# A change to a kernel

A Trainium2 kernel in raw Bass. Each change is traced through the code before it is run; then its result is given, and at the end why.

## The inputs

From the reference program:

~~~python
kernel_name = 'mk_seq_postln_d2_jaxref_r8_f47c53'
~~~

The reference program's inputs, by name, type and shape:

~~~text
L0_attn_x: float32 [8, 1024, 128]
L0_attn_proj_local: float32 [128, 128]
L0_attn_proj_global: float32 [128, 128]
L0_attn_Wl_in: float32 [384, 128]
L0_attn_bl_in: float32 [384]
L0_attn_Wl_out: float32 [128, 128]
L0_attn_bl_out: float32 [128]
L0_attn_Wg_in: float32 [384, 128]
L0_attn_bg_in: float32 [384]
L0_attn_Wg_out: float32 [128, 128]
L0_attn_bg_out: float32 [128]
L0_attn_fusion_w: float32 [2]
L0_attn_ln_gamma: float32 [128]
L0_attn_ln_beta: float32 [128]
L0_ffn_W_r: float32 [128, 128]
L0_ffn_W_k: float32 [128, 128]
L0_ffn_W_v: float32 [128, 128]
L0_ffn_mu_r: float32 [128]
L0_ffn_mu_k: float32 [128]
L1_attn_Wq: float32 [128, 128]
L1_attn_bq: float32 [128]
L1_attn_Wk: float32 [128, 128]
L1_attn_bk: float32 [128]
L1_attn_Wv: float32 [128, 128]
L1_attn_bv: float32 [128]
L1_attn_Wo: float32 [128, 128]
L1_attn_bo: float32 [128]
L1_ffn_w1_w: float32 [512, 128]
L1_ffn_w1_s: float32 [512]
L1_ffn_w2_w: float32 [512, 128]
L1_ffn_w2_s: float32 [512]
L1_ffn_h1_w: float32 [512, 512]
L1_ffn_h1_s: float32 [512]
L1_ffn_h2_w: float32 [512, 512]
L1_ffn_h2_s: float32 [512]
L1_ffn_w3_w: float32 [128, 512]
L1_ffn_w3_s: float32 [128]
~~~

## The kernel

This version passes the check below. Parts that the changes do not touch are left out, as marked.

~~~python
from contextlib import ExitStack
import numpy as np
import concourse.bass as bass
from concourse import mybir
F32 = mybir.dt.float32
BF16 = mybir.dt.bfloat16
F16 = mybir.dt.float16
I32 = mybir.dt.int32
F32R = mybir.dt.float32r
ALU = mybir.AluOpType
ACT = mybir.ActivationFunctionType
AX = mybir.AxisListType
P = 128
BATCH, SEQ = 8, 1024
TILES = BATCH * SEQ // P
UNITS = 2 * TILES
PER_BATCH = SEQ // P
HEADS, HD = 16, 8
RING = 4
J = 4
G = HEADS // J
HIDDEN = 512
HC = HIDDEN // P
GT = 4
GROUPS = TILES // GT
NE = HD + 1
EPS = 1e-5
EPS_LINEAR = 1e-6
VP = 3
NV = VP * HD + 1
SHIFT = 4.875
SPLIT = [(0, 6), (6, 11), (11, 16)]
W4_UP, W4_H1 = 0, 2 * HIDDEN
W4_H2 = W4_H1 + HC * HIDDEN
W4_DOWN = W4_H2 + HC * HIDDEN
W4_END = W4_DOWN + HC * P
C_ID, C_UT, C_LT, C_ONE, C_TRI = 0, P, 2 * P, 3 * P, 4 * P
C_MQ = C_TRI + P
C_MK = C_MQ + J
C_MM = C_MK + G
C_END = C_MM + HEADS
# ... lines 42 to 55 left out
def wait(eng, sem, value):
    if not isinstance(value, int) or value > 0:
        eng.wait_ge(sem, value)
class Chain:
    def __init__(self, eng, sem):
        self.eng, self.sem, self.base, self.k, self.past = eng, sem, 0, 0, 0
    def __call__(self, ins):
        self.k += 1
        ins.then_inc(self.sem, 1)
        self.eng.wait_ge(self.sem, self.past + (self.base + self.k))
    def before(self, passed, links):
        self.base, self.k = self.base + self.k, 0
        self.past = passed * links
    def after(self, passes, links):
        assert self.k == links, (self.k, links)
        self.base, self.k, self.past = self.base + links * passes, 0, 0
def there(t, count=TILES):
    return not isinstance(t, int) or 0 <= t < count
def windows(eng, steps, chain=None, links=0):
    for w in (-1, 0, 1):
        steps(w, w % 2)
    with eng.Fori(1, TILES // 2 - 1) as n:
        if chain:
            chain.before(n - 1, links)
        steps(2 * n, 0)
        steps(2 * n + 1, 1)
    if chain:
        chain.after(TILES // 2 - 2, links)
    for w in range(TILES - 2, TILES + 2):
        steps(w, w % 2)
def tile_of(X, t):
    return X[:, bass.ds(t, 1), :].rearrange("p a n -> p (a n)")
def build(nc, a, out):
    with ExitStack() as ctx:
        def sb(name, shape, dt=F32):
            return ctx.enter_context(nc.sbuf_tensor(name, shape, dt))
        def sem(name):
            return ctx.enter_context(nc.semaphore(name))
        psum = [ctx.enter_context(nc.psum_tensor(f"bank{i}", [P, 512], F32)) for i in range(8)]
        X = sb("X", [P, TILES, P])
        cst = sb("cst", [P, C_END])
        ident = cst[:, C_ID:C_ID + P]
        upper = cst[:, C_UT:C_UT + P]
        lower = cst[:, C_LT:C_LT + P]
        ones = cst[:, C_ONE:C_ONE + P]
# ... lines 101 to 105 left out
        loads = []
        def load(name, shape, src):
            t = sb(name, shape)
            loads.append((t[:], src))
            return t
# ... lines 111 to 122 left out
        wvT = load("wvT", [P, P], a["wvT"])
        mu = load("mu", [P, 2], a["mu"])
        wqkvT = sb("wqkvT", [P, 3, P])
        bqkv = sb("bqkv", [P, 3, P])
        for i, n in enumerate("qkv"):
            loads.append((wqkvT[:, i, :], a[f"lw{n}T"]))
            loads.append((bqkv[:, i, :], a[f"lb{n}"].partition_broadcast(P)))
        woT = load("woT", [P, P], a["lwoT"])
        bo = load("bo", [P, P], a["lbo"].partition_broadcast(P))
        w4 = sb("w4", [P, W4_END])
        w4h = sb("w4h", [P, W4_END], F32R)
        w4l = sb("w4l", [P, W4_END], F32R)
        low_any = sb("low_any", [P, 1])
        low_count = sb("low_count", [1, 1])
        for n, at, rows in (("w1T", W4_UP, P), ("w2T", W4_UP + HIDDEN, P), ("h1T", W4_H1, HIDDEN), ("h2T", W4_H2, HIDDEN)):
            cols = slice(at, at + rows // P * HIDDEN)
            loads.append((w4[:, cols].rearrange("p (c n) -> p c n", n=HIDDEN), a[n].rearrange("(c p) n -> p c n", p=P)))
        loads.append((w4[:, W4_DOWN:W4_END].rearrange("p (c n) -> p c n", n=P), a["w3T"].rearrange("(c p) n -> p c n", p=P)))
        scol = load("scol", [P, 4, HC], a["scol"])
        s3 = load("s3", [P, P], a["w3_s"].partition_broadcast(P))
        weights_in, x_in, consts_ready = sem("weights_in"), sem("x_in"), sem("consts_ready")
        setup_pe, setup_act, setup_dve = sem("setup_pe"), sem("setup_act"), sem("setup_dve")
        w4_high, w4_ready = sem("w4_high"), sem("w4_ready")
        low_counted, low_known = sem("low_counted"), sem("low_known")
        dve_own, pool_own, act_own = sem("dve_own"), sem("pool_own"), sem("act_own")
        stored = sem("stored")
# ... lines 149 to 155 left out
        omu = sb("omu", [P, 2])
        halfs = sb("halfs", [P, 2, HC])
        fb1 = sb("fb1", [P, P])
        st6 = sb("st6", [P, GT, 6])
        rs = sb("rs", [P, GT])
        mvp = [sb(f"mvp{i}", [P, GT, 2]) for i in range(2)]
        xg = sb("xg", [P, GT * P])
        zt = [sb(f"zt{i}", [P, GT, P]) for i in range(2)]
        own_stage = ctx.enter_context(ExitStack())
        def st(name, shape, dt=F32):
            return own_stage.enter_context(nc.sbuf_tensor(name, shape, dt))
# ... lines 167 to 177 left out
        probs = st("probs", [P, 2, G, J * P])
# ... lines 179 to 201 left out
        z_ready, z_stats, x1_ready = sem("z_ready"), sem("z_stats"), sem("x1_ready")
        PJ, M, S, OB, TR, Y = psum[0], psum[1:3], psum[3:5], psum[5], psum[6], psum[7]
# ... lines 204 to 206 left out
        tmp = [st(f"tmp{i}", [P, GT * P]) for i in range(2)]
        ka = st("ka", [P, GT * P])
        th = st("th", [P, GT * P])
        f_xg, f_tr, f_xs, f_mix, f_k, f_ka, f_r, f_th, f_v, f_z, f_stats, x2_ready = map(sem, (
            "f_xg", "f_tr", "f_xs", "f_mix", "f_k", "f_ka", "f_r", "f_th", "f_v", "f_z", "f_stats", "x2_ready"))
        own_stage.close()
        xg3 = [st(f"xg3{i}", [P, P]) for i in range(2)]
        xT3 = st("xT3", [P, P])
        qkv3 = [st(f"qkv3{i}", [P, 3, P]) for i in range(2)]
        va3 = [st(f"va3{i}", [P, HEADS, NE]) for i in range(4)]
        mn3 = st("mn3", [P, 2, P])
        ex3 = st("ex3", [P, 2, P])
        phi = [st(f"phi{i}", [P, 2, P]) for i in range(4)]
        kv = [st(f"kv{i}", [P, HEADS, NE, HD]) for i in range(2)]
        prod = st("prod", [P, HEADS, NE, HD])
        num = st("num", [P, HEADS, NE])
        rec3 = st("rec3", [P, HEADS])
        den3 = st("den3", [P, HEADS])
        o3 = st("o3", [P, P])
        oT3 = st("oT3", [P, P])
        z3 = [st(f"z3{i}", [P, P]) for i in range(2)]
        (l_xg, l_tr, l_xT, l_qkv, l_bias, l_min, l_exp, l_phi, l_kv, l_cum, l_read, l_yread, l_o, l_oT, l_oTs,
         l_y, l_z, l_stats, x3_ready) = map(sem, (
            "l_xg", "l_tr", "l_xT", "l_qkv", "l_bias", "l_min", "l_exp", "l_phi", "l_kv", "l_cum", "l_read", "l_yread",
            "l_o", "l_oT", "l_oTs", "l_y", "l_z", "l_stats", "x3_ready"))
        own_stage.close()
        xTh = st("xTh", [P, GT * P], F32R)
        xTl = st("xTl", [P, GT * P], F32R)
# ... lines 235 to 246 left out
        def _(sp):
# ... lines 248 to 250 left out
            for b in range(BATCH):
                ts = slice(b * PER_BATCH, (b + 1) * PER_BATCH)
                sp.dma_start(X[:, ts, :], x_tok[:, ts, :]).then_inc(x_in, 16)
            with sp.Fori(1, TILES) as w:
                sp.wait_ge(qkv_done, 2 * w)
                sp.dma_start(xTw[:], xT_win[:, bass.ds(w, 1), :].rearrange("p a n -> p (a n)")).then_inc(xT_in, 16)
            with sp.Fori(0, GROUPS) as g:
                sp.wait_ge(x4_ready, g + 1)
                sp.dma_start(out_tok[:, bass.ds(g * GT, GT), :], X[:, bass.ds(g * GT, GT), :]).then_inc(stored, 16)
            sp.wait_ge(stored, 16 * GROUPS)
        @block.tensor
        def _(pe):
# ... lines 263 to 279 left out
            def turn_max(u, b):
                pe.wait_ge(max_ready, u + 1)
                wait(pe, onT_ready, u - 2)
                pe.transpose(TR[:].bitcast(BF16)[:, 0:P], mx[b][:], ident_b[:]).then_inc(mT_done, 1)
# ... lines 284 to 292 left out
            def values(u, b, g):
                if g == 0:
                    wait(pe, o_read, u)
                    pe.wait_ge(v_ready, u + 1)
                pe.wait_ge(high_ready, G * u + g + 1)
                pe.wait_ge(lo_ready[g // 2], 2 * u + g % 2 + 1)
                for j in range(J):
                    h = G * g + j
                    cols = slice(j * P, (j + 1) * P)
                    pe.matmul(OB[:, h * NV:(h + 1) * NV], prh[:, b, g, cols], vs[b][:, h, :], start=True, stop=False)
                    mm = pe.matmul(OB[:, h * NV:(h + 1) * NV], prl[:, b, g, cols], vs[b][:, h, :], start=False, stop=True)
                if g == G - 1:
                    mm.then_inc(o_done, 1)
            def turn_out(u, b):
                pe.wait_ge(on_ready, u + 1)
                pe.wait_ge(mxT_ready, u + 3 if there(u + 2, UNITS) else UNITS)
                wait(pe, onT_ready, u)
                pe.transpose(TR[:, 0:P], on[b][:], ident).then_inc(oT_done, 1)
# ... lines 311 to 346 left out
                        values(u, b, 0)
                        values(u, b, 1)
            windows(pe, steps)
            pe.wait_ge(w4_ready, W4_END // HIDDEN + 1)
            pe.matmul(psum[7][:, 0:1], ones, low_any[:], start=True, stop=True).then_inc(low_counted, 1)
            K2, R2, V2, T2 = psum[0:4]
            pe.wait_ge(x1_ready, TILES)
            def turn_x2(g):
                pe.wait_ge(f_xg, g + 1)
                wait(pe, f_xs, g)
                for t in range(GT):
                    mm = pe.transpose(T2[:, t * P:(t + 1) * P], xg[:, t * P:(t + 1) * P], ident)
                mm.then_inc(f_tr, 1)
            def shift_ffn(g, ahead=True):
                pe.wait_ge(f_mix, g + 1)
                wait(pe, f_ka, g)
                pe.matmul(K2[:], wkT[:], xmix[1][:], start=True, stop=True).then_inc(f_k, 1)
                wait(pe, f_th, g)
                for t in range(GT):
                    mm = pe.matmul(R2[:, t * P:(t + 1) * P], xmix[0][:, t * P:(t + 1) * P], wrT[:], start=True, stop=True)
                mm.then_inc(f_r, 1)
                if ahead:
                    turn_x2(g + 1)
                pe.wait_ge(f_ka, g + 1)
                wait(pe, f_z, g)
                for t in range(GT):
                    mm = pe.matmul(V2[:, t * P:(t + 1) * P], ka[:, t * P:(t + 1) * P], wvT[:], start=True, stop=True)
                mm.then_inc(f_v, 1)
# ... lines 375 to 377 left out
                shift_ffn(2 * n + 1)
            shift_ffn(GROUPS - 2)
            shift_ffn(GROUPS - 1, ahead=False)
            XT, QKV, SUMS, OT, Y3 = psum[0], psum[1], psum[2:5], psum[5], psum[6]
            pe.wait_ge(x2_ready, GROUPS)
            def turn_x3(t, k):
                pe.wait_ge(l_xg, t + 1)
                wait(pe, l_xT, t)
                pe.transpose(XT[:, 0:P], xg3[k % 2][:], ident).then_inc(l_tr, 1)
            def project3(t):
                pe.wait_ge(l_xT, t + 1)
                wait(pe, l_bias, t)
                pe.matmul(QKV[:, 0:3 * P], xT3[:], wqkvT[:].rearrange("p c n -> p (c n)"),
                          start=True, stop=True).then_inc(l_qkv, 1)
            def sums(t, k, part, matrix, start):
                lo, hi = SPLIT[part]
                return pe.matmul(SUMS[part][:, 0:(hi - lo) * NE * HD], matrix,
                                 kv[k % 2][:, lo:hi].rearrange("p h e d -> p (h e d)"),
                                 start=start, stop=True, skip_group_check=True)
            def upto(t, k, part):
                if part == 0:
                    pe.wait_ge(l_kv, t + 1)
                wait(pe, l_read, 3 * (t - 1) + part + 1)
                sums(t, k, part, upper, start=k == 0).then_inc(l_cum, 1)
            def behind(t, k, part):
                pe.wait_ge(l_read, 3 * t + part + 1)
                sums(t, k, part, lower, start=False)
            def turn_o3(t):
                pe.wait_ge(l_o, t + 1)
                wait(pe, l_oTs, t)
                pe.transpose(OT[:, 0:P], o3[:], ident).then_inc(l_oT, 1)
            def out_project3(t):
                pe.wait_ge(l_oTs, t + 1)
                wait(pe, l_yread, t)
                pe.matmul(Y3[:, 0:P], oT3[:], woT[:], start=True, stop=True).then_inc(l_y, 1)
            def batch3(n):
                for k in range(PER_BATCH):
                    t = PER_BATCH * n + k
                    if there(t + 2):
                        turn_x3(t + 2, k)
                    upto(t, k, 0)
                    upto(t, k, 1)
                    if there(t + 2):
                        project3(t + 2)
                    upto(t, k, 2)
                    if there(t - 1):
                        turn_o3(t - 1)
                    if k < PER_BATCH - 1:
                        for part in range(3):
                            behind(t, k, part)
                    if there(t - 1):
                        out_project3(t - 1)
# ... lines 430 to 441 left out
            def products(bank, pairs, parts, turned=False, ready=None):
                for c, (w, x) in enumerate(pairs):
                    if ready:
                        pe.wait_ge(ready[0], ready[1] + (c + 1))
                    for n, (i, j) in enumerate(parts):
                        ab = (x[j], w[i]) if turned else (w[i], x[j])
                        mm = pe.matmul(bank, *ab, start=c == 0 and n == 0, stop=c == len(pairs) - 1 and n == len(parts) - 1)
                return mm
# ... lines 450 to 512 left out
        def _(act):
            act.wait_ge(setup_dve, 1)
            act.activation(fsm[:, 4:6], fsm[:, 2:4], ACT.Exp).then_inc(setup_act, 1)
            def exp_scores(u, b, g):
                act.wait_ge(s_done, G * u + g + 1)
                act.activation(probs[:, b, g, :], S[g % 2][:], ACT.Exp).then_inc(probs_ready, 1)
                act.activation(prh[:, b, g, :], S[g % 2][:], ACT.Exp).then_inc(high_ready, 1)
            def read_out(u, b):
                act.wait_ge(oT_done, u + 1)
                act.activation(onT[b][:], TR[:, 0:P], ACT.Copy).then_inc(onT_ready, 1)
# ... lines 523 to 539 left out
                    if there(u, UNITS):
                        exp_scores(u, b, 3)
            windows(act, steps)
            def split_w4(c):
                cols = slice(c * HIDDEN, (c + 1) * HIDDEN)
                act.activation(w4h[:, cols], w4[:, cols], ACT.Copy).then_inc(w4_high, 1)
            for c in range(W4_END // HIDDEN):
                split_w4(c)
            K2, R2, T2 = psum[0], psum[1], psum[3]
            own = Chain(act, act_own)
            act.wait_ge(x1_ready, TILES)
            def stage_x(g, turned, ready):
                wait(act, turned, g)
                act.activation(xg[:].rearrange("p (t n) -> p t n", t=GT), X[:, bass.ds(GT * g, GT), :], ACT.Copy).then_inc(ready, 1)
            def read_xT2(g, h):
                act.wait_ge(f_tr, g + 1)
                wait(act, f_mix, g - 1)
                if h:
                    act.activation(xs[1][:, 0:1], xs[0][:, GT * P:GT * P + 1], ACT.Copy)
                act.activation(xs[h][:, 1:1 + GT * P], T2[:], ACT.Copy).then_inc(f_xs, 1)
            def group2(g, h, ahead=True, further=True):
                act.wait_ge(f_k, g + 1)
                wait(act, f_v, g)
                own(act.activation(ka[:], K2[:], ACT.Relu))
                act.activation(ka[:], ka[:], ACT.Square).then_inc(f_ka, 1)
                if ahead:
                    read_xT2(g + 1, 1 - h)
                if further:
                    stage_x(g + 2, f_tr, f_xg)
                act.wait_ge(f_r, g + 1)
                wait(act, f_z, g)
                act.activation(th[:], R2[:], ACT.Tanh, scale=0.5).then_inc(f_th, 1)
            stage_x(0, f_tr, f_xg)
            read_xT2(0, 0)
            stage_x(1, f_tr, f_xg)
            group2(0, 0)
            group2(1, 1)
            with act.Fori(1, BATCH - 1) as n:
                own.before(n - 1, 2)
                group2(2 * n, 0)
                group2(2 * n + 1, 1)
            own.after(BATCH - 2, 2)
            group2(GROUPS - 2, 0, further=False)
            group2(GROUPS - 1, 1, ahead=False, further=False)
            XT, OT = psum[0], psum[5]
            act.wait_ge(x2_ready, GROUPS)
            def stage_x3(t, k):
                wait(act, l_tr, t - 1)
                act.activation(xg3[k % 2][:], tile_of(X, t), ACT.Copy).then_inc(l_xg, 1)
            def read_x3(t):
                act.wait_ge(l_tr, t + 1)
                wait(act, l_qkv, t)
                act.activation(xT3[:], XT[:, 0:P], ACT.Copy).then_inc(l_xT, 1)
            def exp3(t):
                act.wait_ge(l_min, t + 1)
                wait(act, l_phi, t)
                act.activation(ex3[:], mn3[:], ACT.Exp).then_inc(l_exp, 1)
            def read_o3(t):
                act.wait_ge(l_oT, t + 1)
                wait(act, l_y, t)
                act.activation(oT3[:], OT[:, 0:P], ACT.Copy).then_inc(l_oTs, 1)
            def batch3(n):
                for k in range(PER_BATCH):
                    t = PER_BATCH * n + k
                    if there(t + 2):
                        read_x3(t + 2)
                    if there(t + 3):
                        stage_x3(t + 3, k + 1)
                    if there(t + 2):
                        exp3(t + 2)
                    if there(t - 1):
                        read_o3(t - 1)
            stage_x3(0, 0)
            stage_x3(1, 1)
            read_x3(0)
            stage_x3(2, 0)
            exp3(0)
            read_x3(1)
            exp3(1)
            batch3(0)
            with act.Fori(1, BATCH - 1) as n:
                batch3(n)
# ... lines 622 to 625 left out
            def read_x4(g):
                act.wait_ge(g_tr, g + 1)
                act.activation(xTh[:], T4[:], ACT.Copy).then_inc(g_xTh, 1)
            def gate_tanh(g, o):
                act.wait_ge(g_u, HC * g + o + 1)
                wait(act, g_gate, HC * g + o - 1)
                act.activation(th4[o % 2][:], U4[o % 2][:], ACT.Tanh, scale=halfs[:, 0, o:o + 1]).then_inc(g_th, 1)
            def round_gated(g, o):
                act.wait_ge(g_gate, HC * g + o + 1)
                act.activation(hah[:, o, :], gated[o % 2][:], ACT.Copy).then_inc(g_hah, 1)
# ... lines 636 to 643 left out
            def split_other(split):
                return g_hc if split is g_hb else g_hb
# ... lines 646 to 683 left out
        def _(dve):
# ... lines 685 to 691 left out
            link(dve.tensor_reduce(fsm[:, 0:1], fw[:], AX.X, ALU.max))
            dve.tensor_scalar(fsm[:, 2:4], fw[:], fsm[:, 0:1], None, ALU.subtract).then_inc(setup_dve, 1)
            dve.tensor_copy(ident_b[:], ident)
            dve.tensor_copy(pick_b[:], cst[:, C_MM:C_END].unsqueeze(2).to_broadcast([P, HEADS, P]))
            dve.tensor_copy(tri_b[:], cst[:, C_TRI:C_TRI + P].unsqueeze(1).to_broadcast([P, J, P]))
            dve.tensor_scalar(omu[:], mu[:], -1.0, 1.0, ALU.mult, ALU.add)
            link(dve.tensor_tensor(halfs[:, 1, :], scol[:, 0, :], scol[:, 1, :], ALU.mult))
            dve.tensor_scalar(halfs[:, 0, :], scol[:, 0, :], 0.5, None, ALU.mult)
            link(dve.tensor_scalar(halfs[:, 1, :], halfs[:, 1, :], 0.5, None, ALU.mult))
            dve.wait_ge(setup_act, 1)
# ... lines 702 to 713 left out
            def over(mask, n):
                return cst[:, mask:mask + n].unsqueeze(2).to_broadcast([P, n, P])
            def copies(bank, n):
                return bank.unsqueeze(1).to_broadcast([P, n, P])
# ... lines 718 to 726 left out
            def reduce_max(u, b, j):
                dve.wait_ge(mq_done, J * u + j + 1)
                dve.tensor_reduce(m32[b][:, j, :], M[j % 2][:].rearrange("p (g k) -> p g k", g=G),
                                  AX.X, ALU.max, negate=True).then_inc(m_reduced, 1)
# ... lines 731 to 736 left out
            def low_part(u, b, g):
                dve.wait_ge(high_ready, G * u + g + 1)
                dve.tensor_tensor(prl[:, b, g, :], probs[:, b, g, :], prh[:, b, g, :], ALU.subtract).then_inc(lo_ready[1], 1)
            def read_max(u, b):
                dve.wait_ge(mT_done, u + 1)
                dve.tensor_copy(mxT[b][:], TR[:].bitcast(BF16)[:, 0:P]).then_inc(mxT_ready, 1)
# ... lines 743 to 789 left out
            LINKS = 4
            windows(dve, steps, link, LINKS)
            V2 = psum[2]
            def statistics(z, m, count, done):
                for t in range(count):
                    dve.bn_stats(st6[:, t, :], z[:, t, :])
                dve.drain()
                for t in range(count):
                    last = dve.bn_aggr(m[:, t, :], st6[:, t, :])
                last.then_inc(done, 1)
            def mix(g, h):
                dve.wait_ge(f_xs, g + 1)
                wait(dve, f_r, g)
                for i in range(2):
                    last = dve.tensor_scalar(tmp[i][:], xs[h][:, 0:GT * P], omu[:, i:i + 1], None, ALU.mult)
                link(last)
                for i in range(2):
                    last = dve.scalar_tensor_tensor(out=xmix[i][:], in0=xs[h][:, 1:1 + GT * P], scalar=mu[:, i:i + 1],
                                                    in1=tmp[i][:], op0=ALU.mult, op1=ALU.add)
                last.then_inc(f_mix, 1)
            def group2(g, h, ahead=True):
                if ahead:
                    mix(g + 1, 1 - h)
                dve.wait_ge(f_v, g + 1)
                dve.wait_ge(f_th, g + 1)
                wait(dve, x2_ready, g - 1)
                z = zt[h][:]
                dve.scalar_tensor_tensor(out=z.rearrange("p t n -> p (t n)"), in0=th[:], scalar=1.0, in1=V2[:],
                                         op0=ALU.add, op1=ALU.mult).then_inc(f_z, 1)
                dve.wait_ge(f_z, g + 1)
                link(dve.scalar_tensor_tensor(out=z, in0=z, scalar=0.5, in1=X[:, bass.ds(GT * g, GT), :],
                                              op0=ALU.mult, op1=ALU.add))
                statistics(z, mvp[h], GT, f_stats)
            for c in range(W4_END // HIDDEN):
                cols = slice(c * HIDDEN, (c + 1) * HIDDEN)
                dve.wait_ge(w4_high, c + 1)
                dve.tensor_tensor(w4l[:, cols], w4[:, cols], w4h[:, cols].bitcast(F32), ALU.subtract).then_inc(w4_ready, 1)
            dve.wait_ge(w4_ready, W4_END // HIDDEN)
            link(dve.tensor_scalar(w4[:], w4l[:].bitcast(F32), 0.0, None, ALU.not_equal))
            dve.tensor_reduce(low_any[:], w4[:], AX.X, ALU.max).then_inc(w4_ready, 1)
            dve.wait_ge(x1_ready, TILES)
            link(dve.memset(xs[0][:, 0:1], 0.0))
            dve.wait_ge(low_counted, 1)
            dve.tensor_copy(low_count[:], psum[7][0:1, 0:1]).then_inc(low_known, 1)
            mix(0, 0)
            group2(0, 0)
            group2(1, 1)
            LINKS = 4
            with dve.Fori(1, BATCH - 1) as n:
                link.before(n - 1, LINKS)
                group2(2 * n, 0)
                group2(2 * n + 1, 1)
            link.after(BATCH - 2, LINKS)
            group2(GROUPS - 2, 0)
            group2(GROUPS - 1, 1, ahead=False)
            QKV, SUMS, Y3 = psum[1], psum[2:5], psum[6]
            def features(t, k):
                dve.wait_ge(l_qkv, t + 1)
                wait(dve, l_kv, t - 3)
                i = k % 2
                dve.tensor_tensor(qkv3[i][:, 0:2, :], QKV[:, 0:2 * P].rearrange("p (c n) -> p c n", c=2),
                                  bqkv[:, 0:2, :], ALU.add)
                dve.tensor_tensor(va3[k % 4][:, :, 0:HD], QKV[:, 2 * P:3 * P].rearrange("p (h d) -> p h d", d=HD),
                                  bqkv[:, 2, :].rearrange("p (h d) -> p h d", d=HD), ALU.add).then_inc(l_bias, 1)
                dve.wait_ge(l_bias, t + 1)
                dve.tensor_scalar(mn3[:], qkv3[i][:, 0:2, :], 0.0, None, ALU.min).then_inc(l_min, 1)
            def elu(t, k):
                dve.wait_ge(l_exp, t + 1)
                dve.scalar_tensor_tensor(out=phi[k % 4][:], in0=qkv3[k % 2][:, 0:2, :], scalar=0.0, in1=ex3[:],
                                         op0=ALU.max, op1=ALU.add).then_inc(l_phi, 1)
            def attend(t, k, part):
                lo, hi = SPLIT[part]
                n = hi - lo
                dve.wait_ge(l_cum, 3 * t + part + 1)
                if part == 0:
                    dve.wait_ge(l_phi, t + 1)
                q = phi[k % 4][:, 0, lo * HD:hi * HD].rearrange("p (h d) -> p h d", d=HD)
                dve.tensor_tensor(prod[:, lo:hi], SUMS[part][:, 0:n * NE * HD].rearrange("p (h e d) -> p h e d", e=NE, d=HD),
                                  q.unsqueeze(2).to_broadcast([P, n, NE, HD]), ALU.mult).then_inc(l_read, 1)
            def quotient(t):
                dve.wait_ge(l_read, 3 * t + 3)
                link(dve.tensor_reduce(num[:], prod[:], AX.X, ALU.add))
                link(dve.tensor_scalar(den3[:].unsqueeze(2), num[:, :, HD:NE], EPS_LINEAR, None, ALU.add))
                link(dve.reciprocal(rec3[:], den3[:]))
                wait(dve, l_oT, t)
                dve.tensor_tensor(o3[:].rearrange("p (h d) -> p h d", d=HD), num[:, :, 0:HD],
                                  rec3[:].unsqueeze(2).to_broadcast([P, HEADS, HD]), ALU.mult).then_inc(l_o, 1)
            def residual3(t, k):
                dve.wait_ge(l_y, t + 1)
                wait(dve, x3_ready, t - 1)
                i = k % 2
                dve.tensor_tensor(z3[i][:], Y3[:, 0:P], bo[:], ALU.add).then_inc(l_yread, 1)
                dve.wait_ge(l_yread, t + 1)
                link(dve.tensor_tensor(z3[i][:], z3[i][:], tile_of(X, t), ALU.add))
                statistics(z3[i][:].unsqueeze(1), mvp[i], 1, l_stats)
            def batch3(n):
                for k in range(PER_BATCH):
                    t = PER_BATCH * n + k
                    attend(t, k, 0)
                    attend(t, k, 1)
                    if there(t + 2):
                        features(t + 2, k + 2)
                    attend(t, k, 2)
                    if there(t + 2):
                        elu(t + 2, k + 2)
                    quotient(t)
                    if there(t - 1):
                        residual3(t - 1, k - 1)
            dve.wait_ge(x2_ready, GROUPS)
            for i in range(4):
                link(dve.memset(va3[i][:], 1.0))
            for t in range(2):
                features(t, t)
                elu(t, t)
            batch3(0)
            LINKS = 4 * PER_BATCH
            with dve.Fori(1, BATCH - 1) as n:
                link.before(n - 1, LINKS)
                batch3(n)
# ... lines 909 to 912 left out
            def low_x(g):
                dve.wait_ge(g_xTh, g + 1)
                dve.tensor_tensor(xTl[:], T4[:], xTh[:].bitcast(F32), ALU.subtract).then_inc(g_xT, 1)
# ... lines 916 to 924 left out
            def low_hidden(g, o, high, low, done, ready):
                dve.wait_ge(done, HC * g + o + 1)
                dve.tensor_tensor(low[:, o, :], hid[o % 2][:], high[:, o, :].bitcast(F32), ALU.subtract).then_inc(ready, 1)
# ... lines 928 to 956 left out
            LINKS = HC
# ... lines 958 to 965 left out
        def _(pool):
# ... lines 967 to 969 left out
            def inverse_std(r, m, count):
                link(pool.tensor_tensor(r[:, 0:count].unsqueeze(2), m[:, 0:count, 1:2], eps[:, 0:count].unsqueeze(2), ALU.add))
                link(pool.tensor_tensor(r[:, 0:count], r[:, 0:count], half[:, 0:count], ALU.pow))
            def spread(col):
                return col.unsqueeze(2).to_broadcast([P, col.shape[1], P])
# ... lines 975 to 999 left out
            def low_part(u, b, g):
                pool.wait_ge(high_ready, G * u + g + 1)
                pool.tensor_tensor(prl[:, b, g, :], probs[:, b, g, :], prh[:, b, g, :], ALU.subtract).then_inc(lo_ready[0], 1)
# ... lines 1003 to 1012 left out
            LINKS = 2 * (7 + 2 * 3)
            windows(pool, steps, link, LINKS)
            def norm(stats, ready, n, z, m, first_tile, count):
                pool.wait_ge(stats, n + 1)
                inverse_std(rs, m, count)
                pool.tensor_tensor(z, z, spread(m[:, 0:count, 0]), ALU.subtract)
                pool.drain()
                pool.tensor_tensor(X[:, bass.ds(first_tile, count), :], z, spread(rs[:, 0:count]), ALU.mult).then_inc(ready, 1)
                pool.wait_ge(ready, n + 1)
# ... lines 1022 to 1025 left out
            link.after(BATCH, 4)
            def products(t, k):
                pool.wait_ge(l_phi, t + 1)
                wait(pool, l_y, 1 if isinstance(t, int) and t == 2 else t - 2)
                pool.tensor_tensor(kv[k % 2][:], va3[k % 4][:].unsqueeze(3).to_broadcast([P, HEADS, NE, HD]),
                                   phi[k % 4][:, 1, :].rearrange("p (h d) -> p h d", d=HD).unsqueeze(2)
                                   .to_broadcast([P, HEADS, NE, HD]), ALU.mult).then_inc(l_kv, 1)
            def batch3(n):
                for k in range(PER_BATCH):
                    t = PER_BATCH * n + k
                    if there(t + 1):
                        products(t + 1, k + 1)
                    if there(t - 1):
                        i = (k - 1) % 2
                        norm(l_stats, x3_ready, t - 1, z3[i][:].unsqueeze(1), mvp[i], t - 1, 1)
            products(0, 0)
            batch3(0)
            LINKS = 2 * PER_BATCH
            with pool.Fori(1, BATCH - 1) as n:
                link.before(n - 1, LINKS)
# ... lines 1046 to 1049 left out
            def low_gated(g):
                for o in range(HC):
                    pool.wait_ge(g_hah, HC * g + o + 1)
                    pool.tensor_tensor(hal[:, o, :], gated[o % 2][:], hah[:, o, :].bitcast(F32), ALU.subtract).then_inc(g_ha, 1)
# ... lines 1054 to 1060 left out
            LINKS = 2
# ... lines 1062 to 1067 left out
def kernel(**inputs):
# ... lines 1069 to 1094 left out
    dram = {n: nc.dram_tensor(f"in_{n}", t.shape, mybir.dt.from_np(t.dtype), kind="ExternalInput").ap()
            for n, t in arrays.items()}
    out = nc.dram_tensor("out_y", [BATCH * SEQ, P], F32, kind="ExternalOutput").ap()
# ... lines 1098 to 1101 left out
~~~

## The check

Each version is built for the chip and then run in the instruction-level simulator with its race detector on. The run must end, and the outputs must be finite and agree with the reference within bounds. A version can fail by a data race, a semaphore race, a deadlock, NaN or inf, wrong values, a read of memory that it has not written, or a refusal by the build. The simulator fills memory that was never written with NaN and refuses most reads of bytes that still belong to an earlier tile.

## Change 1, to the kernel above

~~~diff
--- before.py
+++ after.py
@@ -34,6 +34,7 @@
 W4_H2 = W4_H1 + HC * HIDDEN
 W4_DOWN = W4_H2 + HC * HIDDEN
 W4_END = W4_DOWN + HC * P
+PIECE = W4_END // BATCH
 C_ID, C_UT, C_LT, C_ONE, C_TRI = 0, P, 2 * P, 3 * P, 4 * P
 C_MQ = C_TRI + P
 C_MK = C_MQ + J
@@ -123,26 +124,26 @@
         wvT = load("wvT", [P, P], a["wvT"])
         mu = load("mu", [P, 2], a["mu"])
         wqkvT = sb("wqkvT", [P, 3, P])
-        bqkv = sb("bqkv", [P, 3, P])
+        bqkvo = sb("bqkvo", [P, 4, P])
         for i, n in enumerate("qkv"):
             loads.append((wqkvT[:, i, :], a[f"lw{n}T"]))
-            loads.append((bqkv[:, i, :], a[f"lb{n}"].partition_broadcast(P)))
+            loads.append((bqkvo[:, i, :], a[f"lb{n}"].partition_broadcast(P)))
         woT = load("woT", [P, P], a["lwoT"])
-        bo = load("bo", [P, P], a["lbo"].partition_broadcast(P))
-        w4 = sb("w4", [P, W4_END])
+        loads.append((bqkvo[:, 3, :], a["lbo"].partition_broadcast(P)))
+        b3 = sb("b3", [P, 4, P], BF16)
+        ones_b = sb("ones_b", [P, P], BF16)
+        upper_r = sb("upper_r", [P, P], F32R)
+        lower_r = sb("lower_r", [P, P], F32R)
         w4h = sb("w4h", [P, W4_END], F32R)
         w4l = sb("w4l", [P, W4_END], F32R)
-        low_any = sb("low_any", [P, 1])
+        low_any = sb("low_any", [P, BATCH])
+        low_sum = sb("low_sum", [P, 1])
         low_count = sb("low_count", [1, 1])
-        for n, at, rows in (("w1T", W4_UP, P), ("w2T", W4_UP + HIDDEN, P), ("h1T", W4_H1, HIDDEN), ("h2T", W4_H2, HIDDEN)):
-            cols = slice(at, at + rows // P * HIDDEN)
-            loads.append((w4[:, cols].rearrange("p (c n) -> p c n", n=HIDDEN), a[n].rearrange("(c p) n -> p c n", p=P)))
-        loads.append((w4[:, W4_DOWN:W4_END].rearrange("p (c n) -> p c n", n=P), a["w3T"].rearrange("(c p) n -> p c n", p=P)))
         scol = load("scol", [P, 4, HC], a["scol"])
         s3 = load("s3", [P, P], a["w3_s"].partition_broadcast(P))
         weights_in, x_in, consts_ready = sem("weights_in"), sem("x_in"), sem("consts_ready")
         setup_pe, setup_act, setup_dve = sem("setup_pe"), sem("setup_act"), sem("setup_dve")
-        w4_high, w4_ready = sem("w4_high"), sem("w4_ready")
+        w4_in, w4_high, w4_ready = sem("w4_in"), sem("w4_high"), sem("w4_ready")
         low_counted, low_known = sem("low_counted"), sem("low_known")
         dve_own, pool_own, act_own = sem("dve_own"), sem("pool_own"), sem("act_own")
         stored = sem("stored")
@@ -156,6 +157,7 @@
         omu = sb("omu", [P, 2])
         halfs = sb("halfs", [P, 2, HC])
         fb1 = sb("fb1", [P, P])
+        bsplit = sb("bsplit", [P, 4, P], BF16)
         st6 = sb("st6", [P, GT, 6])
         rs = sb("rs", [P, GT])
         mvp = [sb(f"mvp{i}", [P, GT, 2]) for i in range(2)]
@@ -207,17 +209,23 @@
         tmp = [st(f"tmp{i}", [P, GT * P]) for i in range(2)]
         ka = st("ka", [P, GT * P])
         th = st("th", [P, GT * P])
+        w4 = st("w4", [P, W4_END])
+        w4_loads = [(w4[:, W4_DOWN:W4_END].rearrange("p (c n) -> p c n", n=P), a["w3T"].rearrange("(c p) n -> p c n", p=P))]
+        for n, at, rows in (("w1T", W4_UP, P), ("w2T", W4_UP + HIDDEN, P), ("h1T", W4_H1, HIDDEN), ("h2T", W4_H2, HIDDEN)):
+            cols = slice(at, at + rows // P * HIDDEN)
+            w4_loads.append((w4[:, cols].rearrange("p (c n) -> p c n", n=HIDDEN), a[n].rearrange("(c p) n -> p c n", p=P)))
         f_xg, f_tr, f_xs, f_mix, f_k, f_ka, f_r, f_th, f_v, f_z, f_stats, x2_ready = map(sem, (
             "f_xg", "f_tr", "f_xs", "f_mix", "f_k", "f_ka", "f_r", "f_th", "f_v", "f_z", "f_stats", "x2_ready"))
         own_stage.close()
         xg3 = [st(f"xg3{i}", [P, P]) for i in range(2)]
         xT3 = st("xT3", [P, P])
-        qkv3 = [st(f"qkv3{i}", [P, 3, P]) for i in range(2)]
-        va3 = [st(f"va3{i}", [P, HEADS, NE]) for i in range(4)]
-        mn3 = st("mn3", [P, 2, P])
-        ex3 = st("ex3", [P, 2, P])
+        relu3 = [st(f"relu3{i}", [P, 2, P]) for i in range(2)]
+        ex3 = [st(f"ex3{i}", [P, 2, P]) for i in range(2)]
+        va3 = [st(f"va3{i}", [P, HEADS, NE]) for i in range(2)]
         phi = [st(f"phi{i}", [P, 2, P]) for i in range(4)]
         kv = [st(f"kv{i}", [P, HEADS, NE, HD]) for i in range(2)]
+        kvh = [st(f"kvh{i}", [P, HEADS, NE, HD], F32R) for i in range(2)]
+        kvl = [st(f"kvl{i}", [P, HEADS, NE, HD], F32R) for i in range(2)]
         prod = st("prod", [P, HEADS, NE, HD])
         num = st("num", [P, HEADS, NE])
         rec3 = st("rec3", [P, HEADS])
@@ -225,10 +233,10 @@
         o3 = st("o3", [P, P])
         oT3 = st("oT3", [P, P])
         z3 = [st(f"z3{i}", [P, P]) for i in range(2)]
-        (l_xg, l_tr, l_xT, l_qkv, l_bias, l_min, l_exp, l_phi, l_kv, l_cum, l_read, l_yread, l_o, l_oT, l_oTs,
-         l_y, l_z, l_stats, x3_ready) = map(sem, (
-            "l_xg", "l_tr", "l_xT", "l_qkv", "l_bias", "l_min", "l_exp", "l_phi", "l_kv", "l_cum", "l_read", "l_yread",
-            "l_o", "l_oT", "l_oTs", "l_y", "l_z", "l_stats", "x3_ready"))
+        (l_xg, l_tr, l_xT, l_qkv, l_qread, l_phi, l_kv, l_kvh, l_kvl, l_cum, l_ones,
+         l_read, l_yread, l_o, l_oT, l_oTs, l_y, l_z, l_stats, x3_ready) = map(sem, (
+            "l_xg", "l_tr", "l_xT", "l_qkv", "l_qread", "l_phi", "l_kv", "l_kvh", "l_kvl", "l_cum", "l_ones",
+            "l_read", "l_yread", "l_o", "l_oT", "l_oTs", "l_y", "l_z", "l_stats", "x3_ready"))
         own_stage.close()
         xTh = st("xTh", [P, GT * P], F32R)
         xTl = st("xTl", [P, GT * P], F32R)
@@ -254,6 +262,9 @@
             with sp.Fori(1, TILES) as w:
                 sp.wait_ge(qkv_done, 2 * w)
                 sp.dma_start(xTw[:], xT_win[:, bass.ds(w, 1), :].rearrange("p a n -> p (a n)")).then_inc(xT_in, 16)
+            sp.wait_ge(x1_ready, TILES)
+            for dst, src in w4_loads:
+                sp.dma_start(dst, src).then_inc(w4_in, 16)
             with sp.Fori(0, GROUPS) as g:
                 sp.wait_ge(x4_ready, g + 1)
                 sp.dma_start(out_tok[:, bass.ds(g * GT, GT), :], X[:, bass.ds(g * GT, GT), :]).then_inc(stored, 16)
@@ -347,8 +358,6 @@
                         values(u, b, 0)
                         values(u, b, 1)
             windows(pe, steps)
-            pe.wait_ge(w4_ready, W4_END // HIDDEN + 1)
-            pe.matmul(psum[7][:, 0:1], ones, low_any[:], start=True, stop=True).then_inc(low_counted, 1)
             K2, R2, V2, T2 = psum[0:4]
             pe.wait_ge(x1_ready, TILES)
             def turn_x2(g):
@@ -378,6 +387,8 @@
                 shift_ffn(2 * n + 1)
             shift_ffn(GROUPS - 2)
             shift_ffn(GROUPS - 1, ahead=False)
+            pe.wait_ge(w4_ready, BATCH + 1)
+            pe.matmul(psum[7][:, 0:1], ones, low_sum[:], start=True, stop=True).then_inc(low_counted, 1)
             XT, QKV, SUMS, OT, Y3 = psum[0], psum[1], psum[2:5], psum[5], psum[6]
             pe.wait_ge(x2_ready, GROUPS)
             def turn_x3(t, k):
@@ -386,22 +397,25 @@
                 pe.transpose(XT[:, 0:P], xg3[k % 2][:], ident).then_inc(l_tr, 1)
             def project3(t):
                 pe.wait_ge(l_xT, t + 1)
-                wait(pe, l_bias, t)
+                wait(pe, l_qread, t)
+                pe.matmul(QKV[:, 0:3 * P], ones_b[:], b3[:, 0:3, :].rearrange("p c n -> p (c n)"), start=True, stop=False)
                 pe.matmul(QKV[:, 0:3 * P], xT3[:], wqkvT[:].rearrange("p c n -> p (c n)"),
-                          start=True, stop=True).then_inc(l_qkv, 1)
-            def sums(t, k, part, matrix, start):
+                          start=False, stop=True).then_inc(l_qkv, 1)
+            def sums(k, part, matrix, start):
                 lo, hi = SPLIT[part]
-                return pe.matmul(SUMS[part][:, 0:(hi - lo) * NE * HD], matrix,
-                                 kv[k % 2][:, lo:hi].rearrange("p h e d -> p (h e d)"),
-                                 start=start, stop=True, skip_group_check=True)
+                for kvx in (kvh, kvl):
+                    mm = pe.matmul(SUMS[part][:, 0:(hi - lo) * NE * HD], matrix[:],
+                                   kvx[k % 2][:, lo:hi].rearrange("p h e d -> p (h e d)"),
+                                   start=start and kvx is kvh, stop=True, skip_group_check=True)
+                return mm
             def upto(t, k, part):
                 if part == 0:
-                    pe.wait_ge(l_kv, t + 1)
+                    pe.wait_ge(l_kvl, t + 1)
                 wait(pe, l_read, 3 * (t - 1) + part + 1)
-                sums(t, k, part, upper, start=k == 0).then_inc(l_cum, 1)
+                sums(k, part, upper_r, start=k == 0).then_inc(l_cum, 1)
             def behind(t, k, part):
                 pe.wait_ge(l_read, 3 * t + part + 1)
-                sums(t, k, part, lower, start=False)
+                sums(k, part, lower_r, start=False)
             def turn_o3(t):
                 pe.wait_ge(l_o, t + 1)
                 wait(pe, l_oTs, t)
@@ -409,7 +423,8 @@
             def out_project3(t):
                 pe.wait_ge(l_oTs, t + 1)
                 wait(pe, l_yread, t)
-                pe.matmul(Y3[:, 0:P], oT3[:], woT[:], start=True, stop=True).then_inc(l_y, 1)
+                pe.matmul(Y3[:, 0:P], ones_b[:], b3[:, 3, :], start=True, stop=False)
+                pe.matmul(Y3[:, 0:P], oT3[:], woT[:], start=False, stop=True).then_inc(l_y, 1)
             def batch3(n):
                 for k in range(PER_BATCH):
                     t = PER_BATCH * n + k
@@ -540,11 +555,6 @@
                     if there(u, UNITS):
                         exp_scores(u, b, 3)
             windows(act, steps)
-            def split_w4(c):
-                cols = slice(c * HIDDEN, (c + 1) * HIDDEN)
-                act.activation(w4h[:, cols], w4[:, cols], ACT.Copy).then_inc(w4_high, 1)
-            for c in range(W4_END // HIDDEN):
-                split_w4(c)
             K2, R2, T2 = psum[0], psum[1], psum[3]
             own = Chain(act, act_own)
             act.wait_ge(x1_ready, TILES)
@@ -569,20 +579,28 @@
                 act.wait_ge(f_r, g + 1)
                 wait(act, f_z, g)
                 act.activation(th[:], R2[:], ACT.Tanh, scale=0.5).then_inc(f_th, 1)
+            def split_w4(c):
+                cols = bass.ds(c * PIECE, PIECE)
+                act.activation(w4h[:, cols], w4[:, cols], ACT.Copy).then_inc(w4_high, 1)
             stage_x(0, f_tr, f_xg)
             read_xT2(0, 0)
             stage_x(1, f_tr, f_xg)
             group2(0, 0)
             group2(1, 1)
+            act.wait_ge(w4_in, 16 * len(w4_loads))
             with act.Fori(1, BATCH - 1) as n:
                 own.before(n - 1, 2)
                 group2(2 * n, 0)
+                split_w4(n - 1)
                 group2(2 * n + 1, 1)
             own.after(BATCH - 2, 2)
             group2(GROUPS - 2, 0, further=False)
+            split_w4(BATCH - 2)
+            split_w4(BATCH - 1)
             group2(GROUPS - 1, 1, ahead=False, further=False)
-            XT, OT = psum[0], psum[5]
+            XT, QKV, OT = psum[0], psum[1], psum[5]
             act.wait_ge(x2_ready, GROUPS)
+            act.wait_ge(low_known, 1)
             def stage_x3(t, k):
                 wait(act, l_tr, t - 1)
                 act.activation(xg3[k % 2][:], tile_of(X, t), ACT.Copy).then_inc(l_xg, 1)
@@ -590,10 +608,19 @@
                 act.wait_ge(l_tr, t + 1)
                 wait(act, l_qkv, t)
                 act.activation(xT3[:], XT[:, 0:P], ACT.Copy).then_inc(l_xT, 1)
-            def exp3(t):
-                act.wait_ge(l_min, t + 1)
-                wait(act, l_phi, t)
-                act.activation(ex3[:], mn3[:], ACT.Exp).then_inc(l_exp, 1)
+            def features(t, k):
+                act.wait_ge(l_qkv, t + 1)
+                wait(act, l_phi, t - 1)
+                wait(act, l_kv, t - 1)
+                qk = QKV[:, 0:2 * P].rearrange("p (c n) -> p c n", c=2)
+                act.activation(relu3[k % 2][:], qk, ACT.Relu)
+                act.activation(ex3[k % 2][:], qk, ACT.Exp)
+                act.activation(va3[k % 2][:, :, 0:HD], QKV[:, 2 * P:3 * P].rearrange("p (h d) -> p h d", d=HD),
+                               ACT.Copy).then_inc(l_qread, 1)
+            def round_kv(t, k):
+                act.wait_ge(l_kv, t + 1)
+                wait(act, l_y, 1 if isinstance(t, int) and t == 2 else t - 2)
+                act.activation(kvh[k % 2][:], kv[k % 2][:], ACT.Copy).then_inc(l_kvh, 1)
             def read_o3(t):
                 act.wait_ge(l_oT, t + 1)
                 wait(act, l_y, t)
@@ -601,21 +628,25 @@
             def batch3(n):
                 for k in range(PER_BATCH):
                     t = PER_BATCH * n + k
+                    if there(t + 1):
+                        round_kv(t + 1, k + 1)
                     if there(t + 2):
                         read_x3(t + 2)
                     if there(t + 3):
                         stage_x3(t + 3, k + 1)
-                    if there(t + 2):
-                        exp3(t + 2)
                     if there(t - 1):
                         read_o3(t - 1)
+                    if there(t + 2):
+                        features(t + 2, k + 2)
             stage_x3(0, 0)
             stage_x3(1, 1)
+            act.wait_ge(l_ones, 1)
             read_x3(0)
             stage_x3(2, 0)
-            exp3(0)
+            features(0, 0)
             read_x3(1)
-            exp3(1)
+            features(1, 1)
+            round_kv(0, 0)
             batch3(0)
             with act.Fori(1, BATCH - 1) as n:
                 batch3(n)
@@ -695,6 +726,18 @@
             dve.tensor_copy(pick_b[:], cst[:, C_MM:C_END].unsqueeze(2).to_broadcast([P, HEADS, P]))
             dve.tensor_copy(tri_b[:], cst[:, C_TRI:C_TRI + P].unsqueeze(1).to_broadcast([P, J, P]))
             dve.tensor_scalar(omu[:], mu[:], -1.0, 1.0, ALU.mult, ALU.add)
+            dve.tensor_copy(upper_r[:], upper)
+            dve.tensor_copy(lower_r[:], lower)
+            dve.memset(ones_b[:], 1.0)
+            link(dve.memset(b3[:], 0.0))
+            link(dve.tensor_copy(b3[0:1], bqkvo[0:1]))
+            bs, br = [probs[:, i, 0, :].rearrange("p (c n) -> p c n", n=P) for i in range(2)]
+            link(dve.tensor_copy(bsplit[:], bqkvo[:]))
+            link(dve.tensor_tensor(br, bqkvo[:], bsplit[:], ALU.subtract))
+            link(dve.tensor_copy(bsplit[:], br))
+            dve.tensor_copy(b3[32:33], bsplit[32:33])
+            link(dve.tensor_tensor(bs, br, bsplit[:], ALU.subtract))
+            dve.tensor_copy(b3[64:65], bs[64:65])
             link(dve.tensor_tensor(halfs[:, 1, :], scol[:, 0, :], scol[:, 1, :], ALU.mult))
             dve.tensor_scalar(halfs[:, 0, :], scol[:, 0, :], 0.5, None, ALU.mult)
             link(dve.tensor_scalar(halfs[:, 1, :], halfs[:, 1, :], 0.5, None, ALU.mult))
@@ -820,43 +863,40 @@
                 link(dve.scalar_tensor_tensor(out=z, in0=z, scalar=0.5, in1=X[:, bass.ds(GT * g, GT), :],
                                               op0=ALU.mult, op1=ALU.add))
                 statistics(z, mvp[h], GT, f_stats)
-            for c in range(W4_END // HIDDEN):
-                cols = slice(c * HIDDEN, (c + 1) * HIDDEN)
+            def low_w4(c):
+                cols = bass.ds(c * PIECE, PIECE)
                 dve.wait_ge(w4_high, c + 1)
-                dve.tensor_tensor(w4l[:, cols], w4[:, cols], w4h[:, cols].bitcast(F32), ALU.subtract).then_inc(w4_ready, 1)
-            dve.wait_ge(w4_ready, W4_END // HIDDEN)
-            link(dve.tensor_scalar(w4[:], w4l[:].bitcast(F32), 0.0, None, ALU.not_equal))
-            dve.tensor_reduce(low_any[:], w4[:], AX.X, ALU.max).then_inc(w4_ready, 1)
+                link(dve.tensor_tensor(w4l[:, cols], w4[:, cols], w4h[:, cols].bitcast(F32), ALU.subtract))
+                link(dve.tensor_scalar(w4[:, cols], w4l[:, cols].bitcast(F32), 0.0, None, ALU.not_equal))
+                dve.tensor_reduce(low_any[:, bass.ds(c, 1)], w4[:, cols], AX.X, ALU.max).then_inc(w4_ready, 1)
             dve.wait_ge(x1_ready, TILES)
             link(dve.memset(xs[0][:, 0:1], 0.0))
-            dve.wait_ge(low_counted, 1)
-            dve.tensor_copy(low_count[:], psum[7][0:1, 0:1]).then_inc(low_known, 1)
             mix(0, 0)
             group2(0, 0)
             group2(1, 1)
-            LINKS = 4
+            LINKS = 6
             with dve.Fori(1, BATCH - 1) as n:
                 link.before(n - 1, LINKS)
                 group2(2 * n, 0)
+                low_w4(n - 1)
                 group2(2 * n + 1, 1)
             link.after(BATCH - 2, LINKS)
             group2(GROUPS - 2, 0)
+            low_w4(BATCH - 2)
+            low_w4(BATCH - 1)
             group2(GROUPS - 1, 1, ahead=False)
-            QKV, SUMS, Y3 = psum[1], psum[2:5], psum[6]
-            def features(t, k):
-                dve.wait_ge(l_qkv, t + 1)
-                wait(dve, l_kv, t - 3)
-                i = k % 2
-                dve.tensor_tensor(qkv3[i][:, 0:2, :], QKV[:, 0:2 * P].rearrange("p (c n) -> p c n", c=2),
-                                  bqkv[:, 0:2, :], ALU.add)
-                dve.tensor_tensor(va3[k % 4][:, :, 0:HD], QKV[:, 2 * P:3 * P].rearrange("p (h d) -> p h d", d=HD),
-                                  bqkv[:, 2, :].rearrange("p (h d) -> p h d", d=HD), ALU.add).then_inc(l_bias, 1)
-                dve.wait_ge(l_bias, t + 1)
-                dve.tensor_scalar(mn3[:], qkv3[i][:, 0:2, :], 0.0, None, ALU.min).then_inc(l_min, 1)
+            dve.wait_ge(w4_ready, BATCH)
+            dve.tensor_reduce(low_sum[:], low_any[:], AX.X, ALU.max).then_inc(w4_ready, 1)
+            dve.wait_ge(low_counted, 1)
+            dve.tensor_copy(low_count[:], psum[7][0:1, 0:1]).then_inc(low_known, 1)
+            SUMS, Y3 = psum[2:5], psum[6]
             def elu(t, k):
-                dve.wait_ge(l_exp, t + 1)
-                dve.scalar_tensor_tensor(out=phi[k % 4][:], in0=qkv3[k % 2][:, 0:2, :], scalar=0.0, in1=ex3[:],
-                                         op0=ALU.max, op1=ALU.add).then_inc(l_phi, 1)
+                dve.wait_ge(l_qread, t + 1)
+                dve.scalar_tensor_tensor(out=phi[k % 4][:], in0=ex3[k % 2][:], scalar=1.0, in1=relu3[k % 2][:],
+                                         op0=ALU.min, op1=ALU.add).then_inc(l_phi, 1)
+            def low_kv(t, k):
+                dve.wait_ge(l_kvh, t + 1)
+                dve.tensor_tensor(kvl[k % 2][:], kv[k % 2][:], kvh[k % 2][:].bitcast(F32), ALU.subtract).then_inc(l_kvl, 1)
             def attend(t, k, part):
                 lo, hi = SPLIT[part]
                 n = hi - lo
@@ -878,31 +918,31 @@
                 dve.wait_ge(l_y, t + 1)
                 wait(dve, x3_ready, t - 1)
                 i = k % 2
-                dve.tensor_tensor(z3[i][:], Y3[:, 0:P], bo[:], ALU.add).then_inc(l_yread, 1)
+                dve.tensor_tensor(z3[i][:], Y3[:, 0:P], tile_of(X, t), ALU.add).then_inc(l_yread, 1)
                 dve.wait_ge(l_yread, t + 1)
-                link(dve.tensor_tensor(z3[i][:], z3[i][:], tile_of(X, t), ALU.add))
                 statistics(z3[i][:].unsqueeze(1), mvp[i], 1, l_stats)
             def batch3(n):
                 for k in range(PER_BATCH):
                     t = PER_BATCH * n + k
                     attend(t, k, 0)
                     attend(t, k, 1)
-                    if there(t + 2):
-                        features(t + 2, k + 2)
                     attend(t, k, 2)
+                    if there(t + 1):
+                        low_kv(t + 1, k + 1)
+                    quotient(t)
                     if there(t + 2):
                         elu(t + 2, k + 2)
-                    quotient(t)
                     if there(t - 1):
                         residual3(t - 1, k - 1)
             dve.wait_ge(x2_ready, GROUPS)
-            for i in range(4):
-                link(dve.memset(va3[i][:], 1.0))
-            for t in range(2):
-                features(t, t)
-                elu(t, t)
+            for i in range(2):
+                ins = dve.memset(va3[i][:], 1.0)
+            ins.then_inc(l_ones, 1)
+            elu(0, 0)
+            elu(1, 1)
+            low_kv(0, 0)
             batch3(0)
-            LINKS = 4 * PER_BATCH
+            LINKS = 3 * PER_BATCH
             with dve.Fori(1, BATCH - 1) as n:
                 link.before(n - 1, LINKS)
                 batch3(n)
@@ -1026,19 +1066,20 @@
             link.after(BATCH, 4)
             def products(t, k):
                 pool.wait_ge(l_phi, t + 1)
-                wait(pool, l_y, 1 if isinstance(t, int) and t == 2 else t - 2)
-                pool.tensor_tensor(kv[k % 2][:], va3[k % 4][:].unsqueeze(3).to_broadcast([P, HEADS, NE, HD]),
+                wait(pool, l_kvl, t - 1)
+                pool.tensor_tensor(kv[k % 2][:], va3[k % 2][:].unsqueeze(3).to_broadcast([P, HEADS, NE, HD]),
                                    phi[k % 4][:, 1, :].rearrange("p (h d) -> p h d", d=HD).unsqueeze(2)
                                    .to_broadcast([P, HEADS, NE, HD]), ALU.mult).then_inc(l_kv, 1)
             def batch3(n):
                 for k in range(PER_BATCH):
                     t = PER_BATCH * n + k
-                    if there(t + 1):
-                        products(t + 1, k + 1)
+                    if there(t + 2):
+                        products(t + 2, k + 2)
                     if there(t - 1):
                         i = (k - 1) % 2
                         norm(l_stats, x3_ready, t - 1, z3[i][:].unsqueeze(1), mvp[i], t - 1, 1)
             products(0, 0)
+            products(1, 1)
             batch3(0)
             LINKS = 2 * PER_BATCH
             with pool.Fori(1, BATCH - 1) as n:
~~~

### Trace

1. The hunks in order.
- PIECE = W4_END // BATCH.
- `bqkv`/`bo` become `bqkvo`; new permanent `b3`, `ones_b`, `upper_r`, `lower_r`, `bsplit`, `low_sum`. `low_any` gets 8 columns.
- `w4` moves into the second stage, with `w4_loads` and `w4_in`.
- Third stage: `relu3`, two `ex3`, two `va3`, `kvh`, `kvl`; new semaphores l_qread, l_kvh, l_kvl, l_ones; l_bias, l_min and l_exp go.
- SP issues the w4 DMAs after x1_ready.
- PE: the low count moves behind shift_ffn; bias matmuls are added in psum[1] and psum[6]; sums run over kvh and kvl.
- ACT: split_w4 in the loop, `features`, `round_kv`, a new batch3 order.
- DVE: bias split at setup, low_w4, low_kv, LINKS 6 and 3*PER_BATCH.
- Pool: products runs two tiles ahead and waits on l_kvl.

2. Sizes. W4_END = 1024 + 2048 + 2048 + 512 = 5632, and PIECE = 704 exactly. Moving w4 frees 22528 bytes per partition outside stage two. Stage three gains 2048+2048+9216+9216 and loses 3072+1152+1024+1024, net 16256. The permanent additions are about 3.3 KiB. The full total cannot be formed; stages one and three shrink, and stage two grows only by those permanent additions.

3. Bias split. Row 0 of b3 holds bf16(b), row 32 bf16(b minus that), row 64 the rest; the other rows are zero by the linked memset. `ones_b` sums the rows. Each input of a subtraction but the loaded `bqkvo` is produced under `link`. `bs` and `br` sit in `probs`, whose 512 columns match 4*128, and both are written before they are read. In the PSUM group the bias matmul has start=True and the fp32 one start=False, so the bits are set and the product adds. QKV takes 384 columns, inside one bank. This closes.

4. Does w4 arrive before its reader, and after stage one ends? SP does `sp.wait_ge(x1_ready, TILES)`, then five DMAs on w4_in. ACT waits `16 * len(w4_loads)` = 80, the full total, so a partial count cannot satisfy it. The five column ranges cover 0 to 5632.

5. w4 pieces. ACT's loop n = 1..6 splits 0..5, and 6 and 7 follow. DVE calls low_w4 in the same places and waits `w4_high >= c + 1`. Links per trip on DVE: two group2 with two each, plus two in low_w4, which gives 6. w4_ready reaches 8; the low_sum reduce makes it 9, and PE waits BATCH + 1 = 9. DVE's wait on low_counted comes after group2(15), and PE needs only that count by then. ACT waits low_known before writing stage three, so the overlay on w4 is ordered. No cycle here.

6. Stage three slots. features(t) waits l_phi t-1 and l_kv t-1, covering relu3, ex3 and va3 at depth two. products(t) waits l_kvl t-1, which follows both readers of kv[t-2]. phi at depth four is covered through l_qread and ACT's l_kv wait. The va3 ones column is guarded by `act.wait_ge(l_ones, 1)`. These hold. In residual3 the only link is gone, leaving three in quotient, so 3*PER_BATCH = 24 is right.

7. Stage three prologue and tile 0, by hand. Lines of the PE prologue are left out; the printed waits need l_tr and l_qkv to reach 2 there. ACT does read_x3(0), stage_x3(2), features(0), read_x3(1), features(1), round_kv(0). DVE does elu(0), elu(1), low_kv(0). Pool does products(0) and products(1), since l_phi reaches 2 and its l_kvl wait is skipped.
- ACT at k=0: round_kv(1) needs l_kv 2, which is met, and its l_y value of -1 is skipped. Then read_x3(2) (l_xT = 3), stage_x3(3), and features(2) after project3(2).
- PE at k=0: turn_x3(2), upto(0,0), upto(0,1), project3(2), upto(0,2) and behind. There is no out_project3(-1), so l_y stays 0.
- DVE at k=0: attends, low_kv(1), quotient(0) (l_o = 1), elu(2) (l_phi = 3). Pool's products(2) brings l_kv to 3.

8. Tile 1, with the question of whether round_kv(2) can proceed. ACT's batch3(0) uses Python integers, so at k=1 the first call is round_kv(2, 2). Its second wait is `wait(act, l_y, 1 if isinstance(t, int) and t == 2 else t - 2)`, hence l_y >= 1. The helper issues it, because 1 > 0.
- The only increment of l_y is in out_project3. The first is out_project3(0), which PE calls at k=1 because `there(t - 1)` is false at k=0.
- out_project3(0) begins with `pe.wait_ge(l_oTs, 1)`. Only ACT's read_o3 increments l_oTs, and read_o3(0) is called in ACT's k=1 body after round_kv(2).
- PE does not even get that far. At k=1 it does turn_x3(3), upto(1,0), upto(1,1), then project3(3) with `pe.wait_ge(l_xT, 4)`. The fourth l_xT increment is ACT's read_x3(3), also after round_kv(2).

9. Could another path release it? ACT's stream is in order and its wait blocks all later instructions. l_y is 0 and no other engine raises it. The same wait used to stand in Pool's products(2), where ACT stayed free to run read_x3(3) and read_o3(0); in ACT's own stream it closes a cycle. DVE stalls at attend(1, 2) for l_cum 6, and Pool stalls in norm for l_stats, since residual3(0) needs l_y 1.

10. For later tiles, round_kv(t+1) at step t asks for l_y >= t-1, which out_project3(t-2) supplies at step t-1. That is sound; only the special case t == 2 asks for the current step's own count.

11. Other places, briefly. kvl reuse is ordered through ACT's l_y wait and l_kvh. The F32R matmuls take operands written as F32R by copy, activation or subtract, with 432 or 360 columns inside one bank. min(exp(x), 1) + relu(x) equals the old feature map.

12. Weighing. Setup and stages one and two show no race or build fault in the printed lines. The cycle ACT round_kv(2) → l_y 1 → PE out_project3(0) → l_oTs 1 → ACT read_o3(0) is certain on every schedule. The forecast is a hang at tile 1 of the third stage.

Verdict before the run: it deadlocks (chance of passing: 3 in 100).

### Result

The version deadlocked.

~~~text
DeadlockException: Deadlock detected!
simulate(): machine quiescent with 11 timeline(s) still parked — deadlock:
  Core 0: PE waits for ACT, ACT waits for PE.
  The program has branches, so an instruction said to be still to come may never run.
  Core 0: PE is stuck at I-1558 (EventSemaphore, just before kernel.py:401): l_xT (Sem157) is 3 and must be >= 4. ACT I-4252 (Activation, kernel.py:610) would add 1, but comes 2 instructions after I-4249, where ACT is stuck; 20 more instructions would add to it.
  Core 0: ACT is stuck at I-4249 (Activation, kernel.py:623): l_y (Sem171) is 0 and must be >= 1. PE I-1577 (Matmult, kernel.py:427) would add 1, but comes 13 instructions after I-1558, where PE is stuck; 23 more instructions would add to it.
  Core 0: PL is stuck at I-7433 (EventSemaphore, just before kernel.py:1070): l_phi (Sem160) is 3 and must be >= 4. DVE I-5867 (TensorScalarPtr, kernel.py:895) would add 1, but comes 7 instructions after I-5854, where DVE is stuck; 20 more instructions would add to it.
  Core 0: DVE is stuck at I-5854 
~~~

## Trying a fix

Steps 8 and 9 found it: ACT's l_y wait (0, needs 1) is `round_kv(2)`, while PE's l_xT wait (3, needs 4) is `project3(3)`. The repair needs a PE count following `behind(t - 2)` without current-step ACT work: `upto(t - 1, 0)`'s l_cum, valid for every tile.

~~~diff
--- before.py
+++ after.py
@@ -620,5 +620,5 @@
             def round_kv(t, k):
                 act.wait_ge(l_kv, t + 1)
-                wait(act, l_y, 1 if isinstance(t, int) and t == 2 else t - 2)
+                wait(act, l_cum, 3 * (t - 1) + 1)
                 act.activation(kvh[k % 2][:], kv[k % 2][:], ACT.Copy).then_inc(l_kvh, 1)
             def read_o3(t):
~~~

For tile 2, l_cum must reach 4. `upto(1, 0)` supplies that after `behind(0, 0, 2)`, using only `round_kv(1)`, `low_kv(1)` and `read_x3(2)` at most, so the cycle opens. In later tiles the count also follows the old l_y one in PE order, so kvh and kvl stay protected. No link or space total changes. The remaining risk is a fault hidden behind the hang, such as precision, the tail batch or a left-out line. Chance of passing: 82 in 100.

The patched version passed the check.

The pass confirms that the cycle is gone and that a wait on l_cum suffices in the simulator; the patched version was not run on a chip. It cures the fault with some extra order: `round_kv(1)` now waits for `upto(0, 0, 0)`, though nothing has read that slot yet. The forecast's "using only" is false: `turn_x3(3)` comes first and also needs ACT's `stage_x3(3)`, and `upto(1, 1, 0)` needs DVE's l_read.

## Why change 1 failed

The rule that decides the case is read from the code: an in-order stream cannot wait for a count that depends on its own later instruction. Before the change the same l_y expression stood in Pool's `products`, so ACT stayed free to feed PE. With the new wait kvh is still protected, since the Trainium skill's TensorE page says matmuls complete in program order. ACT is strict FIFO by the skill, so a chip would hang too (not run).

The trace in hindsight. Step 8 decided it, and the message confirms its l_xT cycle. Step 9 is false in "Pool stalls in norm for l_stats": at k=1 Pool calls `products(3, 3)` before `norm`, and the message has it at l_phi 3, needing 4. DVE stalling at `attend(1, 1, 2)` for l_cum 6 agrees with the code, since PE reached only 5. Steps 2 and 7 left the full space total and PE's unprinted prologue open; the build succeeded, and the run reached tile 1, which settles both. Step 11's kvl ordering is also supported by the patched version's pass in the simulator, though with the l_cum wait instead.

To carry over. When a slot-reuse wait moves to another engine's stream, check at every tile, the special-cased ones included, that the instruction raising the count needs nothing that the waiting engine issues after the wait.
